# Attention block with memory projection, two layer norms and ReLU feed-forward

A Trainium2 kernel in raw Bass, and a series of changes to it. Each change is traced through the code, then its result is given.

The kernel processes groups of two sequences in a software pipeline. In iteration i, LN1 works on group i + 2, the projections on i + 1, attention on i, the output projection and LN2 on i - 1, and the feed-forward on i - 2. `run` peels the first and last iterations and loops over the rest, and on the compute engines each iteration has thirteen ticks. The sync engine issues the main copies; the tensor engine multiplies and transposes; the scalar engine does exponentials, Relu and evacuations; the vector and pool engines share the elementwise work. Many operands are split into high and low parts, and counting semaphores, most with one count per group, chunk or slice, order the hand-overs.

## The inputs

The reference program's inputs, by name, type and shape:

~~~text
x: float32 [128, 128, 256]
ctx_1024: float32 [128, 128, 256]
mask_BxSxS2_fk0: float32 [128, 128, 128]
L0_xattn_Wq: float32 [256, 256]
L0_xattn_bq: float32 [256]
L0_xattn_Wk: float32 [256, 256]
L0_xattn_bk: float32 [256]
L0_xattn_Wv: float32 [256, 256]
L0_xattn_bv: float32 [256]
L0_xattn_Wo: float32 [256, 256]
L0_xattn_bo: float32 [256]
L0_xattn_Wg: float32 [256, 256]
L0_xattn_bg: float32 [256]
L0_xattn_W1: float32 [1024, 256]
L0_xattn_b1: float32 [1024]
L0_xattn_W2: float32 [256, 1024]
L0_xattn_b2: float32 [256]
L0_xattn_g1: float32 [256]
L0_xattn_be1: float32 [256]
L0_xattn_g2: float32 [256]
L0_xattn_be2: float32 [256]
~~~

## The kernel

This version passes the check below. Parts that the changes do not touch are left out, as marked.

~~~python
from contextlib import ExitStack
import concourse.bass as bass
from concourse import mybir
ALU = mybir.AluOpType
ACT = mybir.ActivationFunctionType
F32 = mybir.dt.float32
F32R = mybir.dt.float32r
I32 = mybir.dt.int32
P = 128
EPS = 1e-5
MASKED = 1e9
HIGHEST = 3.0e38
RSQRT_SEED = float(0x5F3759DF)
NEWTON_STEPS = 3
TICKS = 13
SCORE_TICKS = {2: 3, 3: 4, 5: 5, 6: 6, 7: 7}
UP_TICKS = (0, 2, 4, 7)
HIDDEN_TICKS = (1, 3, 5, 8)
RELU_TICKS = (0, 3, 5, 7)
DOWN_TICKS = (9, 10, 11, 12)
EXP_TICKS = (0, 1, 2, 3, 5, 6, 7, 9)
INVERT_TICKS = (1, 2, 3, 5, 6, 7, 7, 9)
NORM_TICKS = (1, 2, 3, 5, 6, 7, 8, 9)
TURN_TICKS = (3, 4, 5, 7, 9, 10, 12)
VECTORS = (("g1", 2), ("be1", 2), ("g2", 2), ("be2", 2), ("bq", 2), ("bk", 2), ("b1", 8), ("even_odd", 2))
def later(g):
    return not (isinstance(g, int) and g == 0)
def is_at(i, n):
    return isinstance(i, int) and i == n
def head_of(c, h):
    return 8 * (h // 2) + 2 * c + h % 2
def xattn_block(nc, x, memory, mask, wqT, wkT, wvT, woT, wgT, w1T, w2T,
                vectors, rows, identity, out):
    B, S, D = x.shape
    FF = w1T.shape[1]
    H = 16
    HD = D // H
    GB = 2
    GROUPS = B // GB
    ROWS = GB * S
    KT = D // P
    FT = FF // P
    CH = 4
    CPB = H // CH
    CHUNKS = GB * CPB
    HJ = FT // 2
    assert S == P and D == 2 * P and CHUNKS == 8 and HJ == 4
    x_rows = x.rearrange("(g b) s d -> g s b d", b=GB)
    mem_cols = memory.rearrange("(k p) (g r) -> g p k r", p=P, r=ROWS)
    mask_rows = mask.rearrange("(g b) s t -> g s b t", b=GB)
    out_rows = out.rearrange("(g b) s d -> g s b d", b=GB)
    with ExitStack() as ctx:
        def sb(name, shape, dt=F32):
            return ctx.enter_context(nc.sbuf_tensor(name, shape, dt))
        def bank(name):
            return ctx.enter_context(nc.psum_tensor(name, [P, 512], F32))
        def sem(name):
            return ctx.enter_context(nc.semaphore(name))
# ... lines 59 to 72 left out
        def tiles(n, k):
            return [w[:, :].rearrange("p (k n) -> p k n", k=k) for w in weights[n]]
# ... lines 75 to 93 left out
        attnT = [sb("attnT_hi", [P, KT, ROWS], F32R), sb("attnT_lo", [P, KT, ROWS], F32R)]
        mem_in = sb("mem_in", [P, KT, ROWS])
        memT = [sb("memT_hi", [P, KT, ROWS], F32R), sb("memT_lo", [P, KT, ROWS], F32R)]
        x_res = sb("x_res", [P, GB, D])
        resid = sb("resid", [P, GB, D])
        stats2, mv2 = sb("stats2", [P, GB, 6]), sb("mv2", [P, GB, 2])
        var2, half2 = sb("var2", [P, GB]), sb("half2", [P, GB], I32)
        rstd1, rstd2 = sb("rstd1", [P, GB]), sb("rstd2", [P, GB])
        nhalf1, nhalf2 = sb("nhalf1", [P, GB]), sb("nhalf2", [P, GB])
        newton1, newton2 = sb("newton1", [P, GB]), sb("newton2", [P, GB])
        c1_5 = sb("c1_5", [P, GB])
        xhat2 = sb("xhat2", [P, GB, D])
        zT = [sb("zT_hi", [P, KT, ROWS], F32R), sb("zT_lo", [P, KT, ROWS], F32R)]
        resid_b2 = sb("resid_b2", [P, GB, D])
# ... lines 108 to 124 left out
        pads_set, be1w_set = sem("pads_set"), sem("be1w_set")
        x_loaded, mem_loaded, mask_loaded = sem("x_loaded"), sem("mem_loaded"), sem("mask_loaded")
        xres_loaded, y_stored = sem("xres_loaded"), sem("y_stored")
        ln1_stats, ln1_mean, ln1_var, ln1_half, ln1_seed, ln1_ready = (
# ... lines 129 to 139 left out
        attnT_hi, attnT_split = sem("s_attnT_hi"), sem("attnT_split")
        mem_hi, mem_split = sem("mem_hi"), sem("mem_split")
        proj_ready, xres_biased, resid_ready = sem("proj_ready"), sem("xres_biased"), sem("resid_ready")
        ln2_stats, ln2_mean, ln2_var, ln2_half, ln2_seed, ln2_ready = (
            sem(f"ln2_{n}") for n in ("stats", "mean", "var", "half", "seed", "ready"))
        z_turned, z_hi, z_split = sem("z_turned"), sem("z_hi"), sem("z_split")
        ln1_step, ln1_rstd, ln2_step, ln2_rstd = (sem(n) for n in ("ln1_step", "ln1_rstd", "ln2_step", "ln2_rstd"))
        hid_ready, hid_relu, hid_hi, hid_split = (sem(f"s_hid_{n}") for n in ("ready", "relu", "hi", "split"))
        down_ready, resid_biased, y_summed = sem("down_ready"), sem("resid_biased"), sem("y_summed")
        def stages_before(i):
            if isinstance(i, int):
                return min(max(i + 1, 0), GROUPS), min(max(i - 1, 0), GROUPS)
            return i + 1, i - 1
        def run(eng, iteration, ahead=2, after_first=None, after_second=None):
            def peeled(i):
                iteration(i, *(0 <= g < GROUPS for g in (i + 2, i + 1, i, i - 1, i - 2)))
            for i in range(-2, 3):
                peeled(i)
                if i == -2 and after_first is not None:
                    after_first()
                if i == -1 and after_second is not None:
                    after_second()
            with eng.Fori(3, GROUPS - ahead) as i:
                iteration(i, True, True, True, True, True)
            for i in range(GROUPS - ahead, GROUPS + 2):
                peeled(i)
        SETUP = {"q": (wqT, KT), "k": (wkT, KT), "v": (wvT, KT), "o": (woT, KT), "g": (wgT, KT),
                 "1": (w1T, KT), "2": (w2T, FT)}
        SPLIT_AT = {n: j + 1 for j, n in enumerate(SETUP)}
        SHIFTED = "qkv1"
        SHIFTS_AT = {"q": ffn_ps[:, 0:KT], "k": score_ps[0][:, 0:KT], "v": score_ps[1][:, 0:D],
                     "1": value_ps[:, 0:FT]}
        TERMS = 3
        def raw(name):
            if name == "2":
                return probs[:].rearrange("p c n -> p (c n)")
            if name == "g":
                return y[:].rearrange("p b n -> p (b n)")
            at, n = {"q": (0, 1), "k": (1, 1), "v": (2, 1), "o": (3, 1), "1": (4, 4)}[name]
            return scores[:, at:at + n].rearrange("p t h s -> p (t h s)")
        block = ctx.enter_context(nc.Block())
        @block.sync
        def _(sp):
            def load_weight(name):
                src, k = SETUP[name]
                sp.dma_start(raw(name).rearrange("p (k n) -> p k n", k=k),
                             src.rearrange("(k p) n -> p k n", p=P)).then_inc(weight_loaded[name], 16)
            sp.dma_start(x_in[:], x_rows[0]).then_inc(x_loaded, 16)
            sp.dma_start(vec[:], vectors).then_inc(vec_loaded, 16)
            load_weight("q")
            sp.dma_start(ident[:], identity).then_inc(ident_loaded, 16)
            load_weight("k")
            load_weight("v")
            sp.dma_start(row[:].rearrange("p n d -> p (n d)"),
                         rows.rearrange("(a d) -> a d", a=1).broadcast_to([P, 4 * D])
                         ).then_inc(row_loaded, 16)
            sp.dma_start(mask_in[:], mask_rows[0]).then_inc(mask_loaded, 16)
            load_weight("o")
            load_weight("g")
            sp.dma_start(mem_in[:], mem_cols[0]).then_inc(mem_loaded, 16)
            sp.dma_start(x_res[:], x_rows[0]).then_inc(xres_loaded, 16)
            load_weight("1")
            load_weight("2")
            def known(i, low, high):
                return not isinstance(i, int) or low <= i < high
            def iteration(i, norm, front, attn_, out_, ffn):
                if front:
                    sp.wait_ge(q_split, i + 2)
                    for r in range(CPB):
                        if later(i + 1):
                            sp.wait_ge(scores_ready, CHUNKS * i + CPB + r + 1)
                        for j, high_low in enumerate((1, 0, 0)):
                            sp.dma_start(q_stack[32 * j:32 * j + 32, r].bitcast(F32),
                                         q[high_low][32 * r:32 * r + 32].bitcast(F32)
                                         ).then_inc(q_stacked, 16)
                    sp.wait_ge(k_split, i + 2)
                    for r in range(CPB):
                        for j, high_low in enumerate((0, 1, 0)):
                            sp.dma_start(k_stack[32 * j:32 * j + 32, r].bitcast(F32),
                                         kk[high_low][32 * r:32 * r + 32].bitcast(F32)
                                         ).then_inc(k_stacked[r], 16)
                if known(i, 1, GROUPS):
                    sp.wait_ge(resid_ready, i)
                    sp.dma_start(x_res[:], x_rows[i]).then_inc(xres_loaded, 16)
                if known(i, -1, GROUPS - 2):
                    sp.wait_ge(bias_ready, i + 2)
                    sp.dma_start(mask_in[:], mask_rows[i + 2]).then_inc(mask_loaded, 16)
                if known(i, 0, GROUPS - 1):
                    sp.wait_ge(mem_split, i + 1)
                    sp.dma_start(mem_in[:], mem_cols[i + 1]).then_inc(mem_loaded, 16)
                if known(i, -2, GROUPS - 3):
                    sp.wait_ge(ln1_ready, i + 3)
                    sp.dma_start(x_in[:], x_rows[i + 3]).then_inc(x_loaded, 16)
                if ffn:
                    sp.wait_ge(y_summed, i - 1)
                    sp.dma_start(out_rows[i - 2], y[:]).then_inc(y_stored, 16)
            run(sp, iteration, ahead=3)
            sp.wait_ge(y_stored, 16 * GROUPS)
        @block.scalar
        def _(act):
            act.wait_ge(vec_loaded, 16)
            act.wait_ge(ident_loaded, 16)
# ... lines 242 to 245 left out
            def split_high(src, dst, ready, count, free, freed, done):
                act.wait_ge(ready, count)
                if freed is not None:
                    act.wait_ge(free, freed)
                act.activation(dst[:], src, ACT.Copy).then_inc(done, 1)
            def exponentials(i, k):
                act.wait_ge(scores_masked, CHUNKS * i + k + 1)
                for h in range(CH):
                    last = act.activation(scores[:, k, h, :], scores[:, k, h, :], ACT.Exp,
                                          bias=row_min[:, k, h:h + 1], scale=-1.0,
                                          accum_out=row_sum[:, k, h:h + 1])
                last.then_inc(exps_ready, 1)
            def copy_turned(g, k):
                act.wait_ge(probs_turned, CHUNKS * g + k + 1)
                if k >= CPB or later(g):
                    act.wait_ge(attended, GB * g + k // CPB)
                act.activation(probs[:, k % CPB, :], turn_ps[k % 2][:, :], ACT.Copy
                               ).then_inc(probs_copied, 1)
            def iteration(i, norm, front, attn_, out_, ffn):
                for t in range(TICKS):
                    if out_ and t == 0:
                        copy_turned(i - 1, CHUNKS - 1)
                    if front and t == 0:
                        g = i + 1
                        split_high(by_tile[1], xT[0], x_turned, g + 1, v_ready,
                                   g if later(g) else None, x_hi)
                    if attn_ and t == EXP_TICKS[0]:
                        exponentials(i, 0)
                    if is_at(i, 2) and t == 0:
                        act.wait_ge(shift_added, 4)
                    if attn_ and t == 7:
                        copy_turned(i, TURN_TICKS.index(t))
                    if ffn and t in RELU_TICKS:
                        g, n = i - 2, RELU_TICKS.index(t)
                        act.wait_ge(hid_ready, HJ * g + n + 1)
                        if n >= 2 or later(g):
                            act.wait_ge(hid_split, HJ * g + n - 1)
                        for j in range(2):
                            last = act.activation(hid[:, n % 2, j, :], ffn_ps[:, j * ROWS:(j + 1) * ROWS],
                                                  ACT.Relu, bias=b1c[:, 2 * n + j:2 * n + j + 1])
                        last.then_inc(hid_relu, 1)
                    if attn_ and t in TURN_TICKS and t != 7:
                        copy_turned(i, TURN_TICKS.index(t))
                    if out_ and t == 12:
                        g = i - 1
                        split_high(by_tile[1], zT[0], z_turned, g + 1, hid_ready,
                                   HJ * g if later(g) else None, z_hi)
                    if front and t == 2:
                        g = i + 1
                        if not later(g):
                            act.wait_ge(shift_added, 2)
                        act.wait_ge(q_ready, g + 1)
                        if later(g):
                            act.wait_ge(q_stacked, 16 * TERMS * CPB * g)
                        for k in range(KT):
                            last = act.activation(q[0][:, k, :], by_tile[1][:, k, :], ACT.Identity,
                                                  bias=bqc[:, k:k + 1])
                        last.then_inc(q_high, 1)
                    if front and t == 3:
                        g = i + 1
                        act.wait_ge(k_ready, g + 1)
                        if later(g):
                            act.wait_ge(k_split, g)
                        for k in range(KT):
                            last = act.activation(
                                k_full[:, GB * k:GB * (k + 1), :].rearrange("p b s -> p (b s)"),
                                by_tile[0][:, k, :], ACT.Identity, bias=bkc[:, k:k + 1])
                        last.then_inc(k_copied, 1)
                    if attn_ and t in EXP_TICKS[1:]:
                        exponentials(i, EXP_TICKS.index(t))
            def high_parts():
                for n, name in enumerate("og12"):
                    act.wait_ge(weight_loaded[name], 16)
                    if name == "1":
                        act.wait_ge(shift_ready, len(SHIFTED))
                        w = raw("1").rearrange("p (k n) -> p k n", k=KT)
                        for k in range(KT):
                            last = act.activation(w[:, k, :], w[:, k, :], ACT.Copy, scale=g2c[:, k:k + 1])
                        last.then_inc(up_folded, 1)
                        act.wait_ge(up_folded, 1)
                    act.activation(weights[name][0][:], raw(name), ACT.Copy).then_inc(weights_hi, 1)
            run(act, iteration, after_second=high_parts)
        @block.vector
        def _(dve):
# ... lines 330 to 332 left out
            def add_shift(name):
                dst = {"q": bqc, "k": bkc, "v": bvw, "1": b1c}[name]
                dve.wait_ge(shift_ready, SHIFTED.index(name) + 1)
                if name == "v":
                    dve.wait_ge(row_loaded, 16)
                add = dve.tensor_tensor(dst, SHIFTS_AT[name], dst, ALU.add)
                if name != "q":
                    add.then_inc(shift_added, 1)
                    return
                add.then_inc(folded, 1)
                dve.wait_ge(folded, 1)
                dve.tensor_scalar(bqc, bqc, -HD ** -0.5, None, ALU.mult).then_inc(shift_added, 1)
            def low_part(name):
                dve.tensor_tensor(weights[name][1][:], raw(name), weights[name][0][:], ALU.subtract
                                  ).then_inc(split_lo, 1)
            def fold_and_split(name):
                dve.wait_ge(weight_loaded[name], 16)
                add_shift(name)
                view = raw(name).rearrange("p (k n) -> p k n", k=KT)
                for j in range(KT):
                    last = dve.tensor_scalar(view[:, j, :], view[:, j, :], g1c[:, j:j + 1],
                                             -HD ** -0.5 if name == "q" else 1.0, ALU.mult, ALU.mult)
                last.then_inc(folded, 1)
                n = SHIFTED.index(name)
                dve.wait_ge(folded, n + 2)
                dve.tensor_copy(weights[name][0][:], raw(name)).then_inc(split_hi, 1)
                dve.wait_ge(split_hi, n + 1)
                low_part(name)
            def keys_and_values():
                fold_and_split("k")
                fold_and_split("v")
            def low_parts():
                dve.tensor_tensor(bow, bow, bgw, ALU.add).then_inc(rows_summed, 1)
                add_shift("1")
                for n, name in enumerate("og12"):
                    dve.wait_ge(weights_hi, n + 1)
                    low_part(name)
            def layer_norm_stats(g, src, stats, mv, var, nhalf, half, rstd, sems):
                stats_done, mean_done, var_done, half_done, seed_done = sems
                for b in range(GB):
                    last = dve.bn_stats(stats[:, b, :], src[:, b, :])
                last.then_inc(stats_done, 1)
                dve.wait_ge(pads_set, 1)
                dve.wait_ge(stats_done, g + 1)
                for b in range(GB):
                    last = dve.bn_aggr(mv[:, b, :], stats[:, b, :])
                last.then_inc(mean_done, 1)
                dve.wait_ge(mean_done, g + 1)
                dve.tensor_scalar(var[:], mv[:, :, 1], EPS, None, ALU.add).then_inc(var_done, 1)
                dve.tensor_scalar(nhalf[:], mv[:, :, 1], EPS, -0.5, ALU.add, ALU.mult)
                dve.wait_ge(var_done, g + 1)
                dve.tensor_scalar(half[:], var[:].bitcast(I32), 1, None, ALU.logical_shift_right
                                  ).then_inc(half_done, 1)
                dve.wait_ge(half_done, g + 1)
                dve.tensor_scalar(rstd[:].bitcast(I32), half[:], -1.0, RSQRT_SEED, ALU.mult, ALU.add
                                  ).then_inc(seed_done, 1)
            def inverse_root(g):
                dve.wait_ge(ln2_seed, g + 1)
                steps = (3 * NEWTON_STEPS - 1) * g
                for n in range(NEWTON_STEPS):
                    if n:
                        dve.wait_ge(ln2_step, steps + 3 * n)
                    dve.tensor_tensor(newton2[:], rstd2[:], rstd2[:], ALU.mult).then_inc(ln2_step, 1)
                    dve.wait_ge(ln2_step, steps + 3 * n + 1)
                    dve.tensor_tensor(newton2[:], newton2[:], nhalf2[:], ALU.mult).then_inc(ln2_step, 1)
                    dve.wait_ge(ln2_step, steps + 3 * n + 2)
                    last = dve.scalar_tensor_tensor(out=rstd2[:], in0=newton2[:], scalar=1.5, in1=rstd2[:],
                                                    op0=ALU.add, op1=ALU.mult)
                    last.then_inc(ln2_step if n < NEWTON_STEPS - 1 else ln2_rstd, 1)
            def layer_norm_apply(g, src, mv, rstd, rstd_done, dst, free, done):
                dve.wait_ge(rstd_done, g + 1)
                if later(g):
                    dve.wait_ge(free, g)
                for b in range(GB):
                    last = dve.tensor_scalar(dst[:, b, :], src[:, b, :], mv[:, b, 0:1],
                                             rstd[:, b:b + 1], ALU.subtract, ALU.mult)
                last.then_inc(done, 1)
            def invert_sums(i, k):
                dve.wait_ge(exps_ready, CHUNKS * i + k + 1)
                dve.reciprocal(sum_inv[:, k, :], row_sum[:, k, :]).then_inc(sums_inverted, 1)
            def set_values(g, b):
                dve.wait_ge(v_ready, g + 1)
                if later(g):
                    dve.wait_ge(attended, GB * (g - 1) + b + 1)
                for e in range(2):
                    def heads(rows):
                        return rows.rearrange("p (j e d) -> p j e d", e=2, d=HD)[:, :, e, :]
                    last = dve.tensor_tensor(
                        v_pad[:, b].rearrange("p (j e) d -> p j e d", e=2)[:, :, e, HD * e:HD * (e + 1)],
                        heads(by_seq[0][:, b, :]), heads(bvw), ALU.add)
                last.then_inc(values_set, 1)
            def split_low(src, halves, high, count, done):
                dve.wait_ge(high, count)
                dve.tensor_tensor(halves[1][:], src, halves[0][:], ALU.subtract).then_inc(done, 1)
            def iteration(i, norm, front, attn_, out_, ffn):
                for t in range(TICKS):
                    if out_ and t == 7:
                        g = i - 1
                        dve.wait_ge(proj_ready, g + 1)
                        dve.wait_ge(xres_biased, g + 1)
                        if later(g):
                            dve.wait_ge(resid_biased, g)
                        dve.tensor_tensor(resid[:], by_seq[1], x_res[:], ALU.add
                                          ).then_inc(resid_ready, 1)
                        dve.wait_ge(resid_ready, i)
                        layer_norm_stats(i - 1, resid, stats2, mv2, var2, nhalf2, half2, rstd2,
                                         (ln2_stats, ln2_mean, ln2_var, ln2_half, ln2_seed))
                    if out_ and t == 12:
                        split_low(by_tile[1], zT, z_hi, i, z_split)
                    if ffn and t == 12:
                        g = i - 2
                        dve.wait_ge(down_ready, g + 1)
                        dve.wait_ge(resid_biased, g + 1)
                        if later(g):
                            dve.wait_ge(y_stored, 16 * g)
                        dve.tensor_tensor(y[:], ffn_ps[:, :].rearrange("p (b n) -> p b n", b=GB),
                                          resid_b2[:], ALU.add).then_inc(y_summed, 1)
                    if attn_ and t == 7:
                        invert_sums(i, INVERT_TICKS.index(t))
                    if attn_ and t < CHUNKS:
                        b = t // CPB
                        if t == 0:
                            dve.wait_ge(bias_ready, i + 1)
                        if later(i):
                            dve.wait_ge(probs_turned, CHUNKS * (i - 1) + t + 1)
                        dve.wait_ge(scores_ready, CHUNKS * i + t + 1)
                        dve.memset(carrier[:, t:t + 1], 0.0)
                        for h in range(CH):
                            last = dve.tensor_tensor_reduce(
                                out=scores[:, t, h, :], in0=score_ps[t % 2][:, h * S:(h + 1) * S],
                                in1=mask_bias[:, b, :], scale=1.0, scalar=HIGHEST, op0=ALU.add,
                                op1=ALU.min, accum_out=row_min[:, t, h:h + 1])
                        last.then_inc(scores_masked, 1)
                    if front and t == 0:
                        split_low(by_tile[1], xT, x_hi, i + 2, x_split)
                    if attn_ and t == 1:
                        set_values(i, 1)
                    if attn_:
                        for k in range(CHUNKS):
                            if t == INVERT_TICKS[k] and k != 5:
                                invert_sums(i, k)
                    if norm and t == 5:
                        dve.wait_ge(x_loaded, 16 * (i + 3))
                        layer_norm_stats(i + 2, x_in, stats1, mv1, var1, nhalf1, half1, rstd1,
                                         (ln1_stats, ln1_mean, ln1_var, ln1_half, ln1_seed))
                    if out_ and t == 8:
                        inverse_root(i - 1)
                    if out_ and t == 2:
                        g = i - 1
                        dve.wait_ge(attended, GB * (g + 1))
                        if later(g):
                            dve.wait_ge(proj_ready, g)
                        dve.tensor_copy(attnT[0][:], value_tiles).then_inc(attnT_hi, 1)
                        split_low(value_tiles, attnT, attnT_hi, g + 1, attnT_split)
                    if ffn and t in HIDDEN_TICKS:
                        g, n = i - 2, HIDDEN_TICKS.index(t)
                        dve.wait_ge(hid_relu, HJ * g + n + 1)
                        if n == 0 and later(g):
                            dve.wait_ge(down_ready, g)
                        dve.tensor_copy(hT[0][:, 2 * n:2 * n + 2, :], hid[:, n % 2]).then_inc(hid_hi, 1)
                        if n == HJ - 1:
                            dve.wait_ge(hid_hi, HJ * (g + 1))
                            dve.wait_ge(hid_split, HJ * g + n)
                            dve.tensor_tensor(hT[1][:, 2 * n:2 * n + 2, :], hid[:, n % 2],
                                              hT[0][:, 2 * n:2 * n + 2, :], ALU.subtract
                                              ).then_inc(hid_split, 1)
                    if is_at(i, -1) and t == 3:
                        dve.wait_ge(shift_added, 3)
                    if front and t == 3:
# ... lines 502 to 508 left out
                    if front and t == 5:
                        g = i + 1
                        dve.wait_ge(k_copied, g + 1)
                        if later(g):
                            dve.wait_ge(scores_ready, CHUNKS * i + CPB)
                        for e in range(2):
                            last = dve.tensor_scalar(kk[0][:, :, e, :], k_full[:], par[:, e:e + 1], None,
                                                     ALU.mult)
                        last.then_inc(k_high, 1)
                        dve.wait_ge(k_high, g + 1)
                        for e in range(2):
                            last = dve.scalar_tensor_tensor(
                                out=kk[1][:, :, e, :], in0=k_full[:], scalar=par[:, e:e + 1],
                                in1=kk[0][:, :, e, :], op0=ALU.mult, op1=ALU.subtract)
                        last.then_inc(k_split, 1)
                    if front and t == 10:
                        set_values(i + 1, 0)
                    if front and t == 9:
                        if later(i + 1):
                            dve.wait_ge(scores_masked, CHUNKS * (i + 1))
                        dve.wait_ge(mask_loaded, 16 * (i + 2))
                        dve.tensor_scalar(mask_bias[:], mask_in[:], 1.0, -MASKED, ALU.subtract, ALU.mult
                                          ).then_inc(bias_ready, 1)
                    if out_ and t == 10:
                        layer_norm_apply(i - 1, resid, mv2, rstd2, ln2_rstd, xhat2, z_turned, ln2_ready)
                    if attn_ and t == 10:
                        dve.wait_ge(mem_loaded, 16 * (i + 1))
                        if later(i):
                            dve.wait_ge(proj_ready, i)
                        dve.tensor_copy(memT[0][:], mem_in[:]).then_inc(mem_hi, 1)
                        split_low(mem_in[:], memT, mem_hi, i + 1, mem_split)
                    if is_at(i, -2) and t == 10:
                        fold_and_split("q")
                    if norm and t == 10:
                        layer_norm_apply(i + 2, x_in, mv1, rstd1, ln1_rstd, xhat, x_turned, ln1_ready)
            run(dve, iteration, after_first=keys_and_values, after_second=low_parts)
        @block.gpsimd
        def _(pool):
            pool.memset(c1_5[:], 1.5).then_inc(c1_5_set, 1)
            pool.wait_ge(c1_5_set, 1)
            pool.memset(q_stack[96:P].rearrange("p r k n -> p (r k n)").bitcast(F32), 0.0
                        ).then_inc(zeros_set, 1)
            pool.wait_ge(zeros_set, 1)
            pool.memset(k_stack[96:P].rearrange("p r k e s -> p (r k e s)").bitcast(F32), 0.0
                        ).then_inc(zeros_set, 1)
            pool.wait_ge(zeros_set, 2)
            def inverse_root(g):
                pool.wait_ge(ln1_seed, g + 1)
                steps = (4 * NEWTON_STEPS - 1) * g
                for n in range(NEWTON_STEPS):
                    if n:
                        pool.wait_ge(ln1_step, steps + 4 * n)
                    pool.tensor_tensor(newton1[:], rstd1[:], rstd1[:], ALU.mult).then_inc(ln1_step, 1)
                    pool.wait_ge(ln1_step, steps + 4 * n + 1)
                    pool.tensor_tensor(newton1[:], newton1[:], nhalf1[:], ALU.mult).then_inc(ln1_step, 1)
                    pool.wait_ge(ln1_step, steps + 4 * n + 2)
                    pool.tensor_tensor(newton1[:], newton1[:], c1_5[:], ALU.add).then_inc(ln1_step, 1)
                    pool.wait_ge(ln1_step, steps + 4 * n + 3)
                    last = pool.tensor_tensor(rstd1[:], rstd1[:], newton1[:], ALU.mult)
                    last.then_inc(ln1_step if n < NEWTON_STEPS - 1 else ln1_rstd, 1)
            def iteration(i, norm, front, attn_, out_, ffn):
                for t in range(TICKS):
                    if attn_ and t in NORM_TICKS:
                        k = NORM_TICKS.index(t)
                        pool.wait_ge(sums_inverted, CHUNKS * i + k + 1)
                        pool.tensor_tensor(scores[:, k], scores[:, k],
                                           sum_inv[:, k, :].unsqueeze(2).broadcast_to([P, CH, S]),
                                           ALU.mult).then_inc(probs_normed, 1)
                    if ffn and t in HIDDEN_TICKS[:HJ - 1]:
                        g, n = i - 2, HIDDEN_TICKS.index(t)
                        pool.wait_ge(hid_hi, HJ * g + n + 1)
                        pool.tensor_tensor(hT[1][:, 2 * n:2 * n + 2, :], hid[:, n % 2],
                                           hT[0][:, 2 * n:2 * n + 2, :], ALU.subtract
                                           ).then_inc(hid_split, 1)
                    if norm and t == 5:
                        inverse_root(i + 2)
                    if out_ and t == 4:
                        if is_at(i, 1):
                            pool.wait_ge(rows_summed, 1)
                        pool.wait_ge(xres_loaded, 16 * i)
                        pool.tensor_tensor(x_res[:], x_res[:],
                                           bow[:, :].unsqueeze(1).broadcast_to([P, GB, D]),
                                           ALU.add).then_inc(xres_biased, 1)
                    if ffn and t == 2:
                        g = i - 2
                        pool.wait_ge(resid_ready, g + 1)
                        if later(g):
                            pool.wait_ge(y_summed, g)
                        pool.tensor_tensor(resid_b2[:], resid[:],
                                           b2w[:, :].unsqueeze(1).broadcast_to([P, GB, D]),
                                           ALU.add).then_inc(resid_biased, 1)
            run(pool, iteration)
        @block.tensor
        def _(pe):
# ... lines 603 to 619 left out
            def product(dst, pairs, start=True, stop=True, **more):
                n = len(pairs)
                for j, (lhs, rhs) in enumerate(pairs):
                    pe.matmul(dst, lhs[1], rhs[0], start=start and j == 0, stop=False, **more)
                    pe.matmul(dst, lhs[0], rhs[1], start=False, stop=False, **more)
                    last = pe.matmul(dst, lhs[0], rhs[0], start=False, stop=stop and j == n - 1, **more)
                return last
            def cut(pair, *at):
                return pair[0][at], pair[1][at]
            ALL = slice(None)
            def seq(b):
                return slice(b * S, (b + 1) * S)
            def turn(dst, src):
                for k in range(KT):
                    for b in range(GB):
                        last = pe.transpose(dst[:, k, seq(b)], src[:, b, k * P:(k + 1) * P], ident[:])
                return last
            def up(i, t):
                g, n = i - 2, UP_TICKS.index(t)
                if is_at(i, 2) and n == 0:
                    pe.wait_ge(split_lo, SPLIT_AT["2"])
                if n == 0:
                    pe.wait_ge(z_split, g + 1)
                    if later(g):
                        pe.wait_ge(y_summed, g)
                else:
# ... lines 646 to 652 left out
            def scores_of(i, n):
                b, c = divmod(n, CPB)
                if b == 0:
                    if c == 0:
                        pe.wait_ge(q_stacked, 16 * TERMS * CPB * (i + 1))
                    pe.wait_ge(k_stacked[c], 16 * TERMS * (i + 1))
                if n >= 2 or later(i):
                    pe.wait_ge(scores_masked, CHUNKS * i + n - 1)
                for k in range(KT):
# ... lines 662 to 666 left out
            def turn_chunk(g, k):
                pe.wait_ge(probs_normed, CHUNKS * g + k + 1)
                if k >= 2 or later(g):
                    pe.wait_ge(probs_copied, CHUNKS * g + k - 1)
                for h in range(CH):
                    last = pe.transpose(turn_ps[k % 2][:, h * S:(h + 1) * S], scores[:, k, h, :],
                                        ident[:])
                last.then_inc(probs_turned, 1)
            def values_of(g, b):
                pe.wait_ge(probs_copied, CHUNKS * g + CPB * (b + 1))
                pe.wait_ge(values_set, GB * g + b + 1)
                if b == 0 and later(g):
                    pe.wait_ge(attnT_split, g)
                for k in range(KT):
# ... lines 681 to 687 left out
                last.then_inc(attended, 1)
            def iteration(i, norm, front, attn_, out_, ffn):
                fronts, outs = stages_before(i)
                for t in range(TICKS):
                    if attn_ and t == 0:
                        scores_of(i, 0)
                        scores_of(i, 1)
                    if attn_ and t in SCORE_TICKS:
                        scores_of(i, SCORE_TICKS[t])
                    if attn_ and t == 9:
                        values_of(i, 0)
                    if attn_ and t in TURN_TICKS:
                        turn_chunk(i, TURN_TICKS.index(t))
                    if out_ and t == 0:
                        turn_chunk(i - 1, CHUNKS - 1)
                    if front and t == 0:
# ... lines 704 to 726 left out
                    if out_ and t in (5, 6):
# ... lines 728 to 730 left out
                        if b == 0:
# ... lines 732 to 734 left out
                            elif outs > 0:
                                pe.wait_ge(z_split, outs)
                            pe.wait_ge(mem_split, i)
                        last = product(by_seq[1][:, b, :],
                                       [(cut(attnT, ALL, k, seq(b)), cut(wo, ALL, k)) for k in range(KT)]
                                       + [(cut(memT, ALL, k, seq(b)), cut(wg, ALL, k)) for k in range(KT)])
                        if b == GB - 1:
                            last.then_inc(proj_ready, 1)
                    if front and t == 8:
                        if is_at(i, -1):
# ... lines 745 to 750 left out
                    if out_ and t == 12:
                        pe.wait_ge(ln2_ready, i)
                        pe.wait_ge(resid_ready, i)
                        turn(by_tile[1], xhat2).then_inc(z_turned, 1)
                    if ffn and t in DOWN_TICKS:
                        g, part = i - 2, DOWN_TICKS.index(t)
# ... lines 757 to 773 left out
def kernel(**inputs):
# ... lines 775 to 779 left out
    def give(name, a):
        arrays[name] = np.ascontiguousarray(a)
        args.append(nc.dram_tensor(name, arrays[name].shape, mybir.dt.from_np(arrays[name].dtype),
                                   kind="ExternalInput").ap())
# ... lines 784 to 797 left out
    args.append(nc.dram_tensor("out_dram", shape, F32, kind="ExternalOutput").ap())
# ... lines 799 to 802 left out
~~~

## The check

Each version is built for the chip and then run in the instruction-level simulator with its race detector on. The run must end, and the outputs must be finite and agree with the reference within bounds. A version can fail by a data race (a PSUM bank conflict among them), a semaphore race, a deadlock, NaN or inf, wrong values, a read of memory that it has not written, or a refusal by the build. The simulator fills memory that was never written with NaN and refuses most reads of bytes that still belong to an earlier tile.

## Change 1, to the kernel above

~~~diff
--- before.py
+++ after.py
@@ -19,7 +19,7 @@
 RELU_TICKS = (0, 3, 5, 7)
 DOWN_TICKS = (9, 10, 11, 12)
 EXP_TICKS = (0, 1, 2, 3, 5, 6, 7, 9)
-INVERT_TICKS = (1, 2, 3, 5, 6, 7, 7, 9)
+INVERT_TICKS = (1, 2, 3, 5, 5, 7, 7, 9)
 NORM_TICKS = (1, 2, 3, 5, 6, 7, 8, 9)
 TURN_TICKS = (3, 4, 5, 7, 9, 10, 12)
 VECTORS = (("g1", 2), ("be1", 2), ("g2", 2), ("be2", 2), ("bq", 2), ("bk", 2), ("b1", 8), ("even_odd", 2))
@@ -212,21 +212,24 @@
                             sp.dma_start(q_stack[32 * j:32 * j + 32, r].bitcast(F32),
                                          q[high_low][32 * r:32 * r + 32].bitcast(F32)
                                          ).then_inc(q_stacked, 16)
+                    if known(i, 1, GROUPS):
+                        sp.wait_ge(mem_split, i)
+                        sp.dma_start(mem_in[:], mem_cols[i]).then_inc(mem_loaded, 16)
                     sp.wait_ge(k_split, i + 2)
                     for r in range(CPB):
                         for j, high_low in enumerate((0, 1, 0)):
                             sp.dma_start(k_stack[32 * j:32 * j + 32, r].bitcast(F32),
                                          kk[high_low][32 * r:32 * r + 32].bitcast(F32)
                                          ).then_inc(k_stacked[r], 16)
+                if is_at(i, GROUPS - 1):
+                    sp.wait_ge(mem_split, i)
+                    sp.dma_start(mem_in[:], mem_cols[i]).then_inc(mem_loaded, 16)
                 if known(i, 1, GROUPS):
                     sp.wait_ge(resid_ready, i)
                     sp.dma_start(x_res[:], x_rows[i]).then_inc(xres_loaded, 16)
                 if known(i, -1, GROUPS - 2):
                     sp.wait_ge(bias_ready, i + 2)
                     sp.dma_start(mask_in[:], mask_rows[i + 2]).then_inc(mask_loaded, 16)
-                if known(i, 0, GROUPS - 1):
-                    sp.wait_ge(mem_split, i + 1)
-                    sp.dma_start(mem_in[:], mem_cols[i + 1]).then_inc(mem_loaded, 16)
                 if known(i, -2, GROUPS - 3):
                     sp.wait_ge(ln1_ready, i + 3)
                     sp.dma_start(x_in[:], x_rows[i + 3]).then_inc(x_loaded, 16)
@@ -426,6 +429,8 @@
                 dve.tensor_tensor(halves[1][:], src, halves[0][:], ALU.subtract).then_inc(done, 1)
             def iteration(i, norm, front, attn_, out_, ffn):
                 for t in range(TICKS):
+                    if attn_ and t == 7:
+                        invert_sums(i, INVERT_TICKS.index(t))
                     if out_ and t == 7:
                         g = i - 1
                         dve.wait_ge(proj_ready, g + 1)
@@ -447,8 +452,6 @@
                             dve.wait_ge(y_stored, 16 * g)
                         dve.tensor_tensor(y[:], ffn_ps[:, :].rearrange("p (b n) -> p b n", b=GB),
                                           resid_b2[:], ALU.add).then_inc(y_summed, 1)
-                    if attn_ and t == 7:
-                        invert_sums(i, INVERT_TICKS.index(t))
                     if attn_ and t < CHUNKS:
                         b = t // CPB
                         if t == 0:
@@ -465,11 +468,18 @@
                         last.then_inc(scores_masked, 1)
                     if front and t == 0:
                         split_low(by_tile[1], xT, x_hi, i + 2, x_split)
+                    if out_ and t == 1:
+                        g = i - 1
+                        dve.wait_ge(mem_loaded, 16 * (g + 1))
+                        if later(g):
+                            dve.wait_ge(proj_ready, g)
+                        dve.tensor_copy(memT[0][:], mem_in[:]).then_inc(mem_hi, 1)
+                        split_low(mem_in[:], memT, mem_hi, g + 1, mem_split)
                     if attn_ and t == 1:
                         set_values(i, 1)
                     if attn_:
                         for k in range(CHUNKS):
-                            if t == INVERT_TICKS[k] and k != 5:
+                            if t == INVERT_TICKS[k] and k not in (4, 5):
                                 invert_sums(i, k)
                     if norm and t == 5:
                         dve.wait_ge(x_loaded, 16 * (i + 3))
@@ -521,6 +531,10 @@
                                 out=kk[1][:, :, e, :], in0=k_full[:], scalar=par[:, e:e + 1],
                                 in1=kk[0][:, :, e, :], op0=ALU.mult, op1=ALU.subtract)
                         last.then_inc(k_split, 1)
+                    if attn_ and t == INVERT_TICKS[4]:
+                        invert_sums(i, 4)
+                    if out_ and t == 9:
+                        layer_norm_apply(i - 1, resid, mv2, rstd2, ln2_rstd, xhat2, z_turned, ln2_ready)
                     if front and t == 10:
                         set_values(i + 1, 0)
                     if front and t == 9:
@@ -529,14 +543,6 @@
                         dve.wait_ge(mask_loaded, 16 * (i + 2))
                         dve.tensor_scalar(mask_bias[:], mask_in[:], 1.0, -MASKED, ALU.subtract, ALU.mult
                                           ).then_inc(bias_ready, 1)
-                    if out_ and t == 10:
-                        layer_norm_apply(i - 1, resid, mv2, rstd2, ln2_rstd, xhat2, z_turned, ln2_ready)
-                    if attn_ and t == 10:
-                        dve.wait_ge(mem_loaded, 16 * (i + 1))
-                        if later(i):
-                            dve.wait_ge(proj_ready, i)
-                        dve.tensor_copy(memT[0][:], mem_in[:]).then_inc(mem_hi, 1)
-                        split_low(mem_in[:], memT, mem_hi, i + 1, mem_split)
                     if is_at(i, -2) and t == 10:
                         fold_and_split("q")
                     if norm and t == 10:
@@ -580,7 +586,7 @@
                         pool.tensor_tensor(hT[1][:, 2 * n:2 * n + 2, :], hid[:, n % 2],
                                            hT[0][:, 2 * n:2 * n + 2, :], ALU.subtract
                                            ).then_inc(hid_split, 1)
-                    if norm and t == 5:
+                    if norm and t == 8:
                         inverse_root(i + 2)
                     if out_ and t == 4:
                         if is_at(i, 1):
~~~

The change moves the memT split one iteration later, to `out_ and t == 1`, moves the mem_in reloads to match, and retimes several invert_sums calls, LN2's apply and the pool's inverse_root. Two things are to be checked: whether each mem_in reload follows the previous group's mem_split and precedes its own mem_loaded wait, and whether sums_inverted still counts chunks in order.

At `out_ and t == 1` the vector engine waits for `mem_loaded` 16 * i, copies `mem_in`, and `split_low`, after its `mem_hi` wait, raises `mem_split` to i. The sync engine's iteration i waits for that i before it issues `mem_cols[i]`. The `front` site covers i = 1 to GROUPS - 2, `is_at(i, GROUPS - 1)` the last, and group 0 is loaded in setup. Count 16 * i therefore belongs to a copy issued by iteration i - 1, or for i = 1 to the setup copy, and each reload lands on a buffer already read. The projection reads `memT` after `mem_split` i, and the next copy into `memT` waits for its `proj_ready`.

`INVERT_TICKS` is now (1, 2, 3, 5, 5, 7, 7, 9). The loop takes chunks 0 to 3 at ticks 1, 2, 3, 5; the separate call takes 4 late in tick 5; `INVERT_TICKS.index(t)` gives 5 at the head of tick 7; the loop ends with 6 and 7. `sums_inverted` rises in chunk order.

The pool's tick 8 needs `ln1_seed` from vector tick 5, and the vector engine needs `ln1_rstd` at tick 10. LN2's apply follows `inverse_root` at tick 8.

Verdict: it passes the check.

Result: the version passed the check.

## Change 2, to the kernel above

~~~diff
--- before.py
+++ after.py
@@ -19,7 +19,7 @@
 RELU_TICKS = (0, 3, 5, 7)
 DOWN_TICKS = (9, 10, 11, 12)
 EXP_TICKS = (0, 1, 2, 3, 5, 6, 7, 9)
-INVERT_TICKS = (1, 2, 3, 5, 6, 7, 7, 9)
+INVERT_TICKS = (1, 2, 3, 5, 5, 7, 7, 9)
 NORM_TICKS = (1, 2, 3, 5, 6, 7, 8, 9)
 TURN_TICKS = (3, 4, 5, 7, 9, 10, 12)
 VECTORS = (("g1", 2), ("be1", 2), ("g2", 2), ("be2", 2), ("bq", 2), ("bk", 2), ("b1", 8), ("even_odd", 2))
@@ -469,7 +469,7 @@
                         set_values(i, 1)
                     if attn_:
                         for k in range(CHUNKS):
-                            if t == INVERT_TICKS[k] and k != 5:
+                            if t == INVERT_TICKS[k] and k not in (4, 5):
                                 invert_sums(i, k)
                     if norm and t == 5:
                         dve.wait_ge(x_loaded, 16 * (i + 3))
@@ -521,6 +521,10 @@
                                 out=kk[1][:, :, e, :], in0=k_full[:], scalar=par[:, e:e + 1],
                                 in1=kk[0][:, :, e, :], op0=ALU.mult, op1=ALU.subtract)
                         last.then_inc(k_split, 1)
+                    if attn_ and t == INVERT_TICKS[4]:
+                        invert_sums(i, 4)
+                    if out_ and t == 9:
+                        layer_norm_apply(i - 1, resid, mv2, rstd2, ln2_rstd, xhat2, z_turned, ln2_ready)
                     if front and t == 10:
                         set_values(i + 1, 0)
                     if front and t == 9:
@@ -529,8 +533,6 @@
                         dve.wait_ge(mask_loaded, 16 * (i + 2))
                         dve.tensor_scalar(mask_bias[:], mask_in[:], 1.0, -MASKED, ALU.subtract, ALU.mult
                                           ).then_inc(bias_ready, 1)
-                    if out_ and t == 10:
-                        layer_norm_apply(i - 1, resid, mv2, rstd2, ln2_rstd, xhat2, z_turned, ln2_ready)
                     if attn_ and t == 10:
                         dve.wait_ge(mem_loaded, 16 * (i + 1))
                         if later(i):
@@ -580,7 +582,7 @@
                         pool.tensor_tensor(hT[1][:, 2 * n:2 * n + 2, :], hid[:, n % 2],
                                            hT[0][:, 2 * n:2 * n + 2, :], ALU.subtract
                                            ).then_inc(hid_split, 1)
-                    if norm and t == 5:
+                    if norm and t == 8:
                         inverse_root(i + 2)
                     if out_ and t == 4:
                         if is_at(i, 1):
~~~

The change moves invert_sums for chunk 4 to the end of tick 5's vector work, LN2's layer_norm_apply to tick 9, and the pool's inverse_root to tick 8. Two things are to be checked: whether sums_inverted rises in chunk order for the pool's waits, and whether the pool at tick 8 receives ln1_seed without holding up a step the vector engine needs first.

With `INVERT_TICKS` at (1, 2, 3, 5, 5, 7, 7, 9), the loop skips chunks 4 and 5 and takes 0, 1, 2, 3 at ticks 1, 2, 3, 5. Chunk 4 follows after the `k_split` block of tick 5; its `exps_ready` 8i + 5 comes from scalar tick 5, whose exponentials ask `scores_masked` for 8i + 5, met at vector tick 4. `INVERT_TICKS.index(t)` at tick 7 is 5, ahead of the loop's 6, and 7 comes at tick 9. Eight calls, one increment each, so the pool's `CHUNKS * i + k + 1` stands for chunk k. Slot 4 of `sum_inv` is free for rewriting: tick 5 has already waited for `probs_turned` 8(i - 1) + 6, which lies beyond the previous group's chunk 4.

At tick 8 the pool waits for `sums_inverted` 8i + 7 from vector tick 7, then for `ln1_seed` i + 3 from vector tick 5. The vector engine needs the result, `ln1_rstd`, at tick 10. Its earlier needs, `xres_biased` and `resid_biased` at tick 7 and `hid_split` 4g + 3 at tick 8, come from pool ticks 4, 2 and 5, ahead in the pool's queue. LN2's apply at tick 9 stands behind `inverse_root` at tick 8.

Verdict: it passes the check.

Result: the version passed the check.

## Change 3, on top of change 2

~~~diff
--- before.py
+++ after.py
@@ -273,8 +273,6 @@
                         exponentials(i, 0)
                     if is_at(i, 2) and t == 0:
                         act.wait_ge(shift_added, 4)
-                    if attn_ and t == 7:
-                        copy_turned(i, TURN_TICKS.index(t))
                     if ffn and t in RELU_TICKS:
                         g, n = i - 2, RELU_TICKS.index(t)
                         act.wait_ge(hid_ready, HJ * g + n + 1)
@@ -284,7 +282,7 @@
                             last = act.activation(hid[:, n % 2, j, :], ffn_ps[:, j * ROWS:(j + 1) * ROWS],
                                                   ACT.Relu, bias=b1c[:, 2 * n + j:2 * n + j + 1])
                         last.then_inc(hid_relu, 1)
-                    if attn_ and t in TURN_TICKS and t != 7:
+                    if attn_ and t in TURN_TICKS:
                         copy_turned(i, TURN_TICKS.index(t))
                     if out_ and t == 12:
                         g = i - 1
~~~

The change drops the separate early copy_turned call at tick 7 on the scalar engine, so that tick's copy now follows the Relu block like the others. Two things are to be checked: whether hid_ready and hid_split can reach the Relu's counts without waiting on that copy, and whether probs_copied still rises once per chunk in chunk order.

At tick 7 the Relu has n = 3 and waits for `hid_ready` 4g + 4 and `hid_split` 4g + 2. The latter comes from pool tick 3, after vector tick 3 and the Relu of scalar tick 3. For the former, `up` takes n from `UP_TICKS.index(t)`, so the fourth slice belongs to tensor tick 7. In that tick `turn_chunk(i, 3)` asks `probs_copied` for 8i + 2, which the copies at scalar ticks 3 and 4 supply, and `probs_normed` for 8i + 4, which goes back to the exponentials of scalar tick 3. The count 8i + 4 that the moved copy brings is asked for by `values_of(i, 0)` at tick 9 and `turn_chunk(i, 5)` at tick 10, both behind tick 7. The Relu does not wait on the copy behind it.

`TURN_TICKS` is (3, 4, 5, 7, 9, 10, 12), seven distinct ticks, so the single call site makes chunks 0 to 6 once each. Tick 0 of the next iteration makes chunk 7. `probs_copied` rises by one per chunk, in order.

Verdict: it passes the check.

Result: the version passed the check.

## Change 4, on top of change 1

~~~diff
--- before.py
+++ after.py
@@ -543,8 +543,6 @@
                         dve.wait_ge(mask_loaded, 16 * (i + 2))
                         dve.tensor_scalar(mask_bias[:], mask_in[:], 1.0, -MASKED, ALU.subtract, ALU.mult
                                           ).then_inc(bias_ready, 1)
-                    if is_at(i, -2) and t == 10:
-                        fold_and_split("q")
                     if norm and t == 10:
                         layer_norm_apply(i + 2, x_in, mv1, rstd1, ln1_rstd, xhat, x_turned, ln1_ready)
             run(dve, iteration, after_first=keys_and_values, after_second=low_parts)
~~~

The change removes the vector engine's call fold_and_split("q") from tick 10 of the first peeled iteration. Two things are to be checked: whether folded and split_hi reach the counts that fold_and_split("k") and fold_and_split("v") wait for, and whether both halves of weights["q"] and the scaled bqc are written before the query projection uses them.

`fold_and_split("q")` supplied two increments of `folded`: one inside `add_shift("q")` and one from its scaling loop. `fold_and_split("k")` adds one, through `last.then_inc(folded, 1)`, and then waits for n + 2 with n = `SHIFTED.index("k")` = 1, which is 3. With the call for q gone, `folded` stands at 1 there. The next increment lies in `fold_and_split("v")`, behind this wait in the same queue, and the PSUM page of the Trainium skill states that the vector queue is strict FIFO. The vector engine waits on itself.

It stops in `keys_and_values`, between iterations -2 and -1. In iteration -1 it would have raised `ln1_seed` to 2, for which the pool's `inverse_root(1)` waits, and `x_split` to 1, so the other engines stall in turn.

At the second place, both halves of `weights["q"]` and the scaled `bqc` were the work of the removed call, since `high_parts` and `low_parts` serve "og12". That fault is not reached: the `xT` split for the first query projection belongs to iteration -1. The kernel deadlocks.

Verdict: it deadlocks.

Result: the version deadlocked.

~~~text
DeadlockException: Deadlock detected!
simulate(): machine quiescent with 19 timeline(s) still parked — deadlock:
  core 0 I-1043: parked on SemWait { wait: SyncWait { sync_type: semaphore, id: 110, ant_name: Some("folded"), wait_mode: sem_ge_imm, wait_value: Some(3), wait_reg: None }, receive_overhead_ns: 7 }
  core 0 I-1045: parked on DeviceAcquire { device: Engine { engine: DVE, component: WAIT_STAGE }, role: OTHER, parts: DeviceParts { mask: 65535, mode: 0 } }
  core 0 I-1048: parked on DeviceAcquire { device: Engine { engine: DVE, component: WAIT_STAGE }, role: OTHER, parts: DeviceParts { mask: 65535, mode: 0 } }
  core 0 I-2240: parked on SemWait { wait: SyncWait { sync_type: semaphore, id: 130, ant_name: Some("ln1_seed"), wait_mode: sem_ge_imm, wait_value: Some(2), wait_reg: None }, receive_overhead_ns: 35 }
[cut]
~~~

## Change 5, on top of change 2

~~~diff
--- before.py
+++ after.py
@@ -19,7 +19,7 @@
 RELU_TICKS = (0, 3, 5, 7)
 DOWN_TICKS = (9, 10, 11, 12)
 EXP_TICKS = (0, 1, 2, 3, 5, 6, 7, 9)
-INVERT_TICKS = (1, 2, 3, 5, 5, 7, 7, 9)
+INVERT_TICKS = (1, 2, 3, 5, 6, 7, 7, 9)
 NORM_TICKS = (1, 2, 3, 5, 6, 7, 8, 9)
 TURN_TICKS = (3, 4, 5, 7, 9, 10, 12)
 VECTORS = (("g1", 2), ("be1", 2), ("g2", 2), ("be2", 2), ("bq", 2), ("bk", 2), ("b1", 8), ("even_odd", 2))
~~~

The change sets INVERT_TICKS[4] from 5 to 6, so the separate invert_sums(i, 4) call runs late in tick 6 on the vector engine. Two things are to be checked: whether sums_inverted still counts chunks 3, 4 and 5 in order, and whether the vector engine can reach that call without waiting on anything that needs chunk 4's normalised scores.

`INVERT_TICKS` becomes (1, 2, 3, 5, 6, 7, 7, 9). The loop handles chunk 3 at tick 5 and skips 4 and 5. The separate call matches t == 6 and handles chunk 4. `INVERT_TICKS.index(t)` at tick 7 is still 5, so chunk 5 comes next, ahead of the loop's chunk 6. `sums_inverted` passes 8i + 4, 8i + 5, 8i + 6 in that order, one call per chunk.

Before the late call, tick 6 waits for `scores_ready` 8i + 7. That is `scores_of(i, 6)` at tensor tick 6, which asks `scores_masked` for 8i + 5, met at vector tick 4. The call itself asks `exps_ready` for 8i + 5, from the exponentials of scalar tick 5. Chunk 4's normalised scores are the pool's work at tick 6, and `turn_chunk(i, 4)` asks for them at tensor tick 9, behind `scores_of(i, 6)`. The vector engine's needs at ticks 7 and 8, `xres_biased`, `resid_biased` and `hid_split`, come from pool ticks 4, 2 and 5, ahead of the pool's wait on chunk 4; `ln1_rstd`, from pool tick 8, is asked for at vector tick 10, behind the late call. No circle forms.

Verdict: it passes the check.

Result: the version passed the check.
